# Moving the fourth x1 row tile of each dense group from VectorE to GpSimd, with a new pool_x semaphore and reworked dve_x counts

A Trainium2 kernel in raw Bass, reviewed for correctness before it was run.

## The reference

~~~python
import numpy as np
import jax
import jax.numpy as jnp
def _softmax(x, axis=-1):
    return jax.nn.softmax(x, axis=axis)
def _gelu(x):
    return jax.nn.gelu(x, approximate=True)
def _silu(x):
    return jax.nn.silu(x)
def _sigmoid(x):
    return jax.nn.sigmoid(x)
def _layernorm(x, axis=-1, eps=1e-05):
    m = jnp.mean(x, axis=axis, keepdims=True)
    v = jnp.var(x, axis=axis, keepdims=True)
    return (x - m) / jnp.sqrt(v + eps)
def _scatter_add(tgt, idx, src, axis=0):
    return tgt.at[idx].add(src)
def _segment_sum(src, seg, n):
    return jax.ops.segment_sum(src, seg, n)
kernel_name = 'mk_gnn_resnorm_d2_gnn_r64_18499d'
def setup_inputs(seed: int=0):
    np.random.seed(seed)
    _w = jnp.asarray
    def _rec_inputs():
        import jax
        import jax.numpy as jnp
        _gk = jax.random.key(seed)
        x = -0.000202 + 1 * jax.random.normal(jax.random.fold_in(_gk, 1), (50000, 128), jnp.float32)
        src = jax.random.randint(jax.random.fold_in(_gk, 2), (12500,), 0, 50000, jnp.int32)
        dst = jnp.minimum((50000 * jax.random.uniform(jax.random.fold_in(_gk, 3), (12500,)) ** 2.0).astype(jnp.int32), 49999)
        _o = jnp.argsort(dst, stable=True)
        src = src[_o]
        dst = dst[_o]
        edge_type_16 = jax.random.randint(jax.random.fold_in(_gk, 12), (12500,), 0, 16, jnp.int32)
        edge_weight = jax.random.uniform(jax.random.fold_in(_gk, 13), (12500,), jnp.float32, 0.0, 0.999998)
        return (x, src, dst, edge_type_16, edge_weight)
    x, src, dst, edge_type_16, edge_weight = _rec_inputs()
    def _L0_gnn_setup():
        import jax, jax.numpy as jnp
        import numpy as np
        N = 50000
        E = 9375
        C_IN = 128
        C_OUT = 128
        LN_EPS = 1e-05
        def layer_norm(h, gamma, beta):
            mu = jnp.mean(h, axis=-1, keepdims=True)
            var = jnp.var(h, axis=-1, keepdims=True)
            return (h - mu) * jax.lax.rsqrt(var + LN_EPS) * gamma + beta
        key = jax.random.key(seed)
        ks = jax.random.split(key, 8)
        x = jax.random.normal(ks[0], (N, C_IN), dtype=jnp.float32)
        edge_index = jax.random.randint(ks[1], (2, E), 0, N, dtype=jnp.int64)
        edge_weight = jax.random.uniform(ks[2], (E,), dtype=jnp.float32)
        lim1 = 1.0 / np.sqrt(C_IN)
        pool_w = jax.random.uniform(ks[3], (C_IN, C_IN), minval=-lim1, maxval=lim1, dtype=jnp.float32)
        pool_b = jax.random.uniform(ks[4], (C_IN,), minval=-lim1, maxval=lim1, dtype=jnp.float32)
        lim2 = 1.0 / np.sqrt(2 * C_IN)
        final_w = jax.random.uniform(ks[5], (2 * C_IN, C_OUT), minval=-lim2, maxval=lim2, dtype=jnp.float32)
        final_b = jax.random.uniform(ks[6], (C_OUT,), minval=-lim2, maxval=lim2, dtype=jnp.float32)
        return {'x': x, 'edge_index': edge_index, 'edge_weight': edge_weight, 'pool_w': pool_w, 'pool_b': pool_b, 'ln_pool_g': jnp.ones((C_IN,), jnp.float32), 'ln_pool_b': jnp.zeros((C_IN,), jnp.float32), 'final_w': final_w, 'final_b': final_b, 'ln_final_g': jnp.ones((C_OUT,), jnp.float32), 'ln_final_b': jnp.zeros((C_OUT,), jnp.float32), 'coeff_raw': jnp.float32(0.5)}
    _L0_gnn_all = _L0_gnn_setup()
    _L0_gnn_in = {k: v for k, v in _L0_gnn_all.items() if k in ('pool_w', 'pool_b', 'ln_pool_g', 'ln_pool_b', 'final_w', 'final_b', 'ln_final_g', 'ln_final_b', 'coeff_raw')}
    del _L0_gnn_all
    def _L1_gnn_setup():
        import jax, jax.numpy as jnp
        import numpy as np
        N = 100000
        E = 25000
        IN_CH = 128
        OUT_CH = 128
        NUM_REL = 16
        NUM_BASES = 8
        key = jax.random.key(seed)
        k1, k2, k3, k4, k5, k6 = jax.random.split(key, 6)
        x = jax.random.normal(k1, (N, IN_CH), dtype=jnp.float32)
        edge_index = jax.random.randint(k2, (2, E), 0, N, dtype=jnp.int64)
        edge_type = jax.random.randint(k3, (E,), 0, NUM_REL, dtype=jnp.int64)
        wscale = np.sqrt(6.0 / (IN_CH + OUT_CH)).astype(np.float32)
        weight = jax.random.uniform(k4, (NUM_BASES + 1, IN_CH, OUT_CH), dtype=jnp.float32, minval=-wscale, maxval=wscale)
        cscale = np.sqrt(6.0 / (NUM_REL + NUM_BASES)).astype(np.float32)
        comp = jax.random.uniform(k5, (NUM_REL, NUM_BASES), dtype=jnp.float32, minval=-cscale, maxval=cscale)
        bias = jnp.zeros((OUT_CH,), dtype=jnp.float32)
        return {'x': x, 'weight': weight, 'comp': comp, 'bias': bias, 'edge_index': edge_index, 'edge_type': edge_type, 'num_nodes': N}
    _L1_gnn_all = _L1_gnn_setup()
    _L1_gnn_in = {k: v for k, v in _L1_gnn_all.items() if k in ('weight', 'comp', 'bias')}
    del _L1_gnn_all
    return {'x': x, 'src': src, 'dst': dst, 'edge_type_16': edge_type_16, 'edge_weight': edge_weight, 'L0_gnn_pool_w': _L0_gnn_in['pool_w'], 'L0_gnn_pool_b': _L0_gnn_in['pool_b'], 'L0_gnn_ln_pool_g': _L0_gnn_in['ln_pool_g'], 'L0_gnn_ln_pool_b': _L0_gnn_in['ln_pool_b'], 'L0_gnn_final_w': _L0_gnn_in['final_w'], 'L0_gnn_final_b': _L0_gnn_in['final_b'], 'L0_gnn_ln_final_g': _L0_gnn_in['ln_final_g'], 'L0_gnn_ln_final_b': _L0_gnn_in['ln_final_b'], 'L0_gnn_coeff_raw': _L0_gnn_in['coeff_raw'], 'L1_gnn_weight': _L1_gnn_in['weight'], 'L1_gnn_comp': _L1_gnn_in['comp'], 'L1_gnn_bias': _L1_gnn_in['bias']}
def reference(x, src, dst, edge_type_16, edge_weight, L0_gnn_pool_w, L0_gnn_pool_b, L0_gnn_ln_pool_g, L0_gnn_ln_pool_b, L0_gnn_final_w, L0_gnn_final_b, L0_gnn_ln_final_g, L0_gnn_ln_final_b, L0_gnn_coeff_raw, L1_gnn_weight, L1_gnn_comp, L1_gnn_bias):
    import jax
    import jax.numpy as jnp
    def _L0_gnn_ref(x, edge_index, edge_weight, pool_w, pool_b, ln_pool_g, ln_pool_b, final_w, final_b, ln_final_g, ln_final_b, coeff_raw):
        import jax, jax.numpy as jnp
        import numpy as np
        N = 50000
        E = 9375
        C_IN = 128
        C_OUT = 128
        LN_EPS = 1e-05
        def layer_norm(h, gamma, beta):
            mu = jnp.mean(h, axis=-1, keepdims=True)
            var = jnp.var(h, axis=-1, keepdims=True)
            return (h - mu) * jax.lax.rsqrt(var + LN_EPS) * gamma + beta
        src, dst = (edge_index[0], edge_index[1])
        coeff = jax.nn.softplus(coeff_raw)
        edge_features = x[src] * (1.0 + coeff * edge_weight[:, None])
        pooled = edge_features @ pool_w + pool_b
        pooled = jax.nn.relu(layer_norm(pooled, ln_pool_g, ln_pool_b))
        aggregate = jax.ops.segment_max(pooled, dst, num_segments=x.shape[0])
        aggregate = jnp.maximum(aggregate, 0.0)
        h = jnp.concatenate([x, aggregate], axis=-1)
        h = h @ final_w + final_b
        return jax.nn.relu(layer_norm(h, ln_final_g, ln_final_b))
    def _L1_gnn_ref(x, weight, comp, bias, edge_index, edge_type, num_nodes):
        import jax, jax.numpy as jnp
        import numpy as np
        N = 100000
        E = 25000
        IN_CH = 128
        OUT_CH = 128
        NUM_REL = 16
        NUM_BASES = 8
        src = edge_index[0]
        dst = edge_index[1]
        num_bases = comp.shape[1]
        coeff = comp[edge_type]
        msg = x[src]
        aggs = [jax.ops.segment_sum(msg * coeff[:, b:b + 1], dst, num_segments=num_nodes) for b in range(num_bases)]
        agg = jnp.stack(aggs, axis=1)
        deg = jax.ops.segment_sum(jnp.ones((src.shape[0],), dtype=x.dtype), dst, num_segments=num_nodes)
        agg = agg / jnp.maximum(deg, 1.0)[:, None, None]
        feat = jnp.concatenate([agg.reshape(num_nodes, -1), x], axis=1)
        out = feat @ weight.reshape(-1, weight.shape[-1]) + bias
        return out
    edge_index = jnp.stack([src, dst])
    x = _layernorm(x + _L0_gnn_ref(x, edge_index, edge_weight, L0_gnn_pool_w, L0_gnn_pool_b, L0_gnn_ln_pool_g, L0_gnn_ln_pool_b, L0_gnn_final_w, L0_gnn_final_b, L0_gnn_ln_final_g, L0_gnn_ln_final_b, L0_gnn_coeff_raw), axis=-1)
    x = _layernorm(x + _L1_gnn_ref(x, L1_gnn_weight, L1_gnn_comp, L1_gnn_bias, edge_index, edge_type_16, 50000), axis=-1)
    return x
_drawn_inputs = setup_inputs
def setup_inputs(seed=0):
    import zlib
    import numpy as np
    out = dict(_drawn_inputs(seed))
    spreads = {'L0_gnn_ln_pool_g': (1.0, 0.2),
     'L0_gnn_ln_pool_b': (0.0, 0.62),
     'L0_gnn_ln_final_g': (1.0, 0.2),
     'L0_gnn_ln_final_b': (0.0, 0.1),
     'L1_gnn_bias': (0.0, 0.1)}
    factors = {'edge_weight': 8.0, 'L0_gnn_pool_b': 5.554}
    for name, (base, spread) in spreads.items():
        noise = np.random.default_rng([zlib.crc32(name.encode()), seed]).standard_normal(out[name].shape)
        drawn = base * np.exp(spread * noise) if base else spread * noise
        out[name] = jnp.asarray(drawn.astype(out[name].dtype))
    for name, factor in factors.items():
        out[name] = (out[name] * factor).astype(out[name].dtype)
    return out
~~~

## The kernel before

This version passed the check below.

Parts that the change does not touch are left out, as marked.

~~~python
from contextlib import ExitStack
from functools import partial
import concourse.bass as bass
from concourse import mybir
P = 128
CH = 4
SRC = CH
NB = 8
REL = 16
PARTS = 3
LN_EPS = 1e-5
SKIP = 1 << 20
SLOTS = 4
TYPE_TILES = 8
LINE_BLOCKS = 4
GATHER_SLOTS = 4
OUT_LAG = 5
UNIT = 4
LEAD = 5
PAIR = 2
LATE = 8
COEF_SLOTS = 3
MASK_TILES = 14
APART_TILES = 7
APART = -3.0e38
ALU = mybir.AluOpType
ACT = mybir.ActivationFunctionType
# ... lines 28 to 32 left out
AX_X = mybir.AxisListType.X
# ... lines 34 to 48 left out
def gnn_kernel(nc, x, src_cols, dst_cols, dst_next_cols, dst_rows, dst_prev_rows, type_line,
               weight_cols, pool_w, pool_b, ln_pool_g, ln_pool_b, final_w, final_b, ln_final_g, ln_final_b,
               coeff_raw, weight, comp, bias, out):
    N, D = x.shape
    TILES = src_cols.shape[1]
    EP = TILES * P
    ROWS = CH * P
    DENSE = -(-N // ROWS)
    TAIL = (N - (DENSE - 1) * ROWS) // CH
    EDGE = -(-TILES // CH)
    GROUPS = DENSE + EDGE
    LAST_TILES = TILES - (EDGE - 1) * CH
    PAIRS = TILES // PAIR
    BLOCKS = -(-TILES // TYPE_TILES)
    LINES = -(-BLOCKS // LINE_BLOCKS)
    LINE_STEP = EDGE // 6
    TYPE_STEP = GROUPS - 13
    EDGE_ORDER = DENSE + 6
    DEGREES = TYPE_STEP - 5
    assert TILES % MASK_TILES == 0
    assert DENSE == TILES and D == P and (N - (DENSE - 1) * ROWS) % CH == 0 and TILES % PAIR == 0
    LAST_A = GROUPS + 6
    UNITS = -(-TILES // UNIT)
    LAST_C = UNITS + 2
    x1_table = nc.dram_tensor("x1_table", [N + EP, D], F32).ap()
    mask_line = nc.dram_tensor("mask_line", [1, TILES * P], U8).ap()
    apart_line = nc.dram_tensor("apart_line", [1, TILES * P], BF16).ap()
    x_dst_table = nc.dram_tensor("x_dst_table", [P, TILES * D], F32).ap()
    coef_line = nc.dram_tensor("coef_line", [TILES, NB, P], F32).ap()
    with ExitStack() as ctx:
        def sb(name, shape, dt=F32):
            return ctx.enter_context(nc.sbuf_tensor(name, shape, dt))
        def sem(name):
            return ctx.enter_context(nc.semaphore(name))
# ... lines 83 to 147 left out
        out_tiles = work[:, 2 * UNIT:2 * UNIT + SLOTS * UNIT, :]
        seg = agg_now[0:TILES, :, :, :].rearrange("p b c d -> p (b c) d")
        prod = agg_all[:, 0:2 * NB * UNIT, :].rearrange("p (b m t) d -> p b m t d", b=2, m=NB)
        sums = agg_now[:, :, 0:UNIT, :]
        y_rows = work[:, 0:2 * UNIT, :].rearrange("p (b t) d -> p b t d", b=2)
        ps = ctx.enter_context(nc.psum_tensor("ps", [P, 8, 512], F32))
        def banks(a, n):
            return ps[:, a:a + n, :].rearrange("p b n -> p (b n)")
        XT, H = banks(0, 2), [banks(2, 1), banks(3, 1)]
        VT, HE, PT = banks(4, 1), ps[:, 5, 0:D], ps[:, 5, D:2 * D]
        Y = [banks(6, 1), banks(7, 1)]
        HALF = NB // 2
        DT = banks(1, 1)
        GT, GX, MT, ST = banks(4, 1), [banks(k, 1) for k in (4, 5, 0, 1)], [banks(2, 1), banks(3, 1)], [banks(6, 1), banks(7, 1)]
        TY = banks(5, 1)
        names = ("first_in", "pool_in", "rest_in", "coeff_in", "e_weight_in", "vectors_in", "bases_in", "rows_of_dst_in", "index_in", "edges_in", "mask_made", "mask_stored",
                 "types_in", "comp_in", "types_cast", "types_t", "onehot_made", "onehot_pe", "onehot_copied", "line_pe", "line_made", "const_ready", "ident_ready", "scat_ready",
                 "setup_dve", "bases_dve", "base_sums", "bases_ready", "soft_dve", "soft_act", "pe_a", "act_a", "pe_b", "pe_e", "act_h", "dve_q", "act_q",
                 "dve_t", "dve_te", "pool_b", "apart_stored", "agg_ready", "act_e", "scaled", "e_ready", "dve_v", "dve_x", "act_x", "dve_o", "pe_c", "pe_cp", "act_c", "dve_scan", "pe_d",
                 "act_y", "act_o", "dve_own", "deg_dve", "deg_pe", "root_centred", "col_sums", "root_ready", "c_own", "pe_g", "act_g",
                 "dve_prod", "pe_m", "dve_y", "dve_sum", "pe_s", "dve_r", "act_r", "act_out")
        S = {n: sem(n) for n in names}
        def sems(name, n):
            return [sem(f"{name}{j}") for j in range(n)]
        rows_in, dst_in, src_in = sems("rows_in", SLOTS), sems("dst_in", SLOTS), sems("src_in", SLOTS)
        dst_stored = sems("dst_stored", SLOTS)
        x1_stored, x1_scattered, out_stored = sems("x1_stored", 2), sems("x1_scattered", LEAD), sems("out_stored", 2)
        x1_in, out_scattered = sems("x1_in", GATHER_SLOTS), sems("out_scattered", SLOTS)
        line_stored, coefs_in = sems("line_stored", LINES), sems("coefs_in", COEF_SLOTS)
        masks_in, apart_in = sems("masks_in", TILES // MASK_TILES), sems("apart_in", 2)
        full = (DENSE - 1) * ROWS
        x_groups, x1_groups, out_groups = (
            t[0:full, :].rearrange("(g p c) d -> g p (c d)", p=P, c=CH) for t in (x, x1_table, out))
        x_tail, x1_tail, out_tail = (t[full:N, :].rearrange("(p c) d -> p (c d)", c=CH) for t in (x, x1_table, out))
        W_TOP, W_POOL, W_BOT, W_ROOT, W_BASE = 0, 1, 2, 3, 4
        GAM_F, BET_F, GAM_P, BET_P = 3, 4, 5, 6
        N_CONST = 10
        X1_ACT = CH - 1
        def tiles_in(q):
            return min(UNIT, TILES - q * UNIT)
# ... lines 188 to 197 left out
        RES, TOP, ROOT, EDG = 0, CH, 2 * CH, 3 * CH
        def cols(a, b):
            return slice(a * D, b * D)
        def is_group(c, k):
            return 0 <= c - k < GROUPS
        def is_dense(c, k):
            return 0 <= c - k < DENSE
        def is_tile(c, k):
            return 0 <= c - LATE - k < TILES
        def since(c, first, every):
            assert (c - first) % every == 0
            return (c - first) // every
        def x1_tile(g, m):
            return x1[:, g % 2, m, :] if g < DENSE else agg_all[:, (g - DENSE) * CH + m, :]
        block = ctx.enter_context(nc.Block(no_gpsimd_drain=True))
        @block.sync
        def _(sp):
# ... lines 215 to 244 left out
            def coef_load(q):
# ... lines 246 to 250 left out
                sp.dma_start(coefs[:, q % COEF_SLOTS, :, :, :].rearrange("p t b e -> p (t b e)"),
                             coef_line[q * PAIR:(q + 1) * PAIR].rearrange("(o t) b e -> o (t b e)", o=1)
                             .broadcast_to([P, PAIR * NB * P])).then_inc(coefs_in[q % COEF_SLOTS], 16)
            def step(s):
                c = s
                b = c % 2
                if c == 2:
                    sp.wait_ge(S["mask_made"], 2)
                    sp.dma_start(apart_line.rearrange("o (t e) -> (o t) e", e=P), apart_rows[:, :]).then_inc(S["apart_stored"], 16)
                    sp.dma_start(mask_line.rearrange("o (t e) -> (o t) e", e=P), same_rows[:, :]).then_inc(S["mask_stored"], 16)
                if c == 4:
                    sp.wait_ge(S["apart_stored"], 16)
                    apart_load(0)
                    sp.wait_ge(S["mask_stored"], 16)
# ... lines 265 to 269 left out
                if is_tile(c, -1):
# ... lines 271 to 273 left out
                    sp.dma_start(x_dst_table[:, bass.ds(t * D, D)], x_dst[:, slot, :]).then_inc(dst_stored[slot], 16)
                if DENSE <= c + 1 < GROUPS:
                    tiles = min((c + 2 - DENSE) * CH, TILES)
                    for j in range(SLOTS):
                        sp.wait_ge(dst_stored[j], 16 * len(range(j, tiles, SLOTS)))
                if is_group(c, -1) and c + 1 >= SLOTS:
                    sp.wait_ge(S["dve_v"], s - 2)
                    load(c + 1)
                k = since_apart(c)
                if k is not None:
                    apart_load(k)
                if c == 24:
                    sp.dma_start(w_cen[:, W_BASE:W_BASE + NB, :], weight[0:NB].rearrange("b k n -> k b n")) \
                        .then_inc(S["bases_in"], 16)
                if c == 26:
                    sp.dma_start(types_i[:, :], type_line.rearrange("o (t e) -> (o t) e", e=P)) \
                        .then_inc(S["types_in"], 16)
                    sp.wait_ge(S["const_ready"], N_CONST)
                if 28 <= c < 28 + TYPE_TILES:
                    k = c - 28
                    sp.dma_start(comp_blocks[k * REL:(k + 1) * REL, k * NB:(k + 1) * NB], comp) \
                        .then_inc(S["comp_in"], 16)
                if is_dense(c, 4):
                    sp.wait_ge(S["act_x"], s - 3)
                    sp.wait_ge(S["dve_x"], s - 3)
                    b_ = x1[:, b, :, :].rearrange("p c d -> p (c d)")
                    tail = c - 4 == DENSE - 1
                    sp.dma_start(x1_tail if tail else x1_groups[s - 4], b_[0:TAIL] if tail else b_) \
                        .then_inc(x1_stored[b], 16)
                if is_dense(c, 7):
                    sp.wait_ge(S["dve_o"], s - 6)
                    b_ = outb[:, b, :, :].rearrange("p c d -> p (c d)")
                    tail = c - 7 == DENSE - 1
                    sp.dma_start(out_tail if tail else out_groups[s - 7], b_[0:TAIL] if tail else b_) \
                        .then_inc(out_stored[b], 16)
                r = line_of(c, 5)
                if r is not None:
                    sp.wait_ge(S["line_made"], r + 1)
                    for j, k in enumerate(blocks_of(r)):
                        n = tiles_of(k)
                        sp.dma_start(coef_line[k * TYPE_TILES:k * TYPE_TILES + n].rearrange("t b e -> (t b) e"),
                                     line_rows[0:n * NB, r % 2, j * P:(j + 1) * P]).then_inc(line_stored[r], 16)
                if 0 <= c - TYPE_STEP - 10 < COEF_SLOTS:
# ... lines 317 to 322 left out
        def _(pool):
# ... lines 324 to 341 left out
            last_node = pool.to_reg(N - 1)
            def indirect(*args):
                return pool.indirect_dma_start(*args, bounds_check=last_node, oob_is_err=False)
            def by(columns, t):
                return bass.IndirectOffsetOnAxis(ap=columns[:, t:t + 1].bitcast(U32), axis=0)
            def gather(rows_of, table, columns, t):
                return pool.indirect_dma_start(rows_of, None, table, by(columns, t))
            def gather_src(t):
                slot = t % SLOTS
                gather(rows[:, slot, SRC, :], x[:, :], src_i, t).then_inc(src_in[slot], 16)
            def gather_dst(t):
                slot = t % SLOTS
                indirect(x_dst[:, slot, :], None, x[:, :], by(dst_i, t)).then_inc(dst_in[slot], 16)
            def scale_src(t):
                slot = t % SLOTS
                pool.wait_ge(src_in[slot], 16 * (t // SLOTS + 1))
                r = rows[:, slot, SRC, :]
                pool.tensor_tensor(r, r, e_scale[:, t:t + 1].broadcast_to([P, D]), ALU.mult).then_inc(S["scaled"], 1)
            def step(s):
                b = s % 2
                if s == 3:
                    pool.wait_ge(S["vectors_in"], 16 * 4)
                if is_dense(s, 3):
                    pool.wait_ge(S["dve_t"], s - 2)
                    h = hn[:, (s - 3) % SLOTS, :, :]
                    pool.tensor_tensor(h, h, vec_raw[:, BET_F:BET_F + 1, :].broadcast_to([P, CH, D]),
                                       ALU.add).then_inc(S["pool_b"], 1)
                if is_tile(s, -3):
                    t = s + 3 - LATE
                    if t >= SLOTS:
                        pool.wait_ge(dst_stored[t % SLOTS], 16 * since(t, t % SLOTS, SLOTS))
                    gather_dst(t)
                if is_tile(s, -1):
                    if s + 1 == LATE:
                        pool.wait_ge(S["e_ready"], 1)
                    scale_src(s + 1 - LATE)
                if is_tile(s, -3):
                    need(pool, S["pe_a"], s)
                    gather_src(s + 3 - LATE)
                if is_group(s, 4) and not is_dense(s, 4):
                    d = s - 4 - DENSE
                    n = LAST_TILES if s - 4 == GROUPS - 1 else CH
                    if d == 0:
                        pool.wait_ge(S["scat_ready"], 1)
                        for j in range(2):
                            pool.wait_ge(x1_stored[j], 16 * (DENSE // 2))
                    pool.wait_ge(S["act_x"], s - 3)
                    pool.wait_ge(S["dve_x"], s - 3)
                    for m in range(n):
                        pool.indirect_dma_start(x1_table[:, :], by(scat_x, d * CH + m), x1_tile(s - 4, m), None) \
                            .then_inc(x1_scattered[d % LEAD], 16)
            for s in range(LAST_A + 1):
                step(s)
            for j in range(LEAD):
                tiles = sum(min(CH, TILES - d * CH) for d in range(j, EDGE, LEAD))
                pool.wait_ge(x1_scattered[j], 16 * tiles)
            for j in range(2):
                pool.wait_ge(out_stored[j], 16 * (DENSE // 2))
            def gather_x1(q):
                slot = q % GATHER_SLOTS
                for n in range(tiles_in(q)):
                    gather(gathered[:, slot * UNIT + n, :], x1_table[0:N, :], src_i, q * UNIT + n) \
                        .then_inc(x1_in[slot], 16)
            for q in range(GATHER_SLOTS - 1):
                gather_x1(q)
            def step_c(s):
# ... lines 408 to 414 left out
                        indirect(out[:, :], by(scat_i, done * UNIT + n), out_tiles[:, done % SLOTS * UNIT + n, :], None) \
                            .then_inc(out_scattered[done % SLOTS], 16)
            for s in range(UNITS + OUT_LAG):
                step_c(s)
            for j in range(SLOTS):
                pool.wait_ge(out_scattered[j], 16 * sum(tiles_in(q) for q in range(j, UNITS, SLOTS)))
        @block.tensor
        def _(pe):
            pe.wait_ge(S["ident_ready"], 1)
            pe.wait_ge(S["const_ready"], N_CONST)
            def step(s):
                c = s
                slot, b = c % SLOTS, c % 2
                if c == 5:
                    pe.wait_ge(S["root_ready"], 2)
                def turned():
                    if is_group(c, 5):
                        pe.wait_ge(S["act_x"], s - 4)
                        pe.wait_ge(S["dve_x"], s - 4)
                        need(pe, S["act_c"], s - 5)
                        for m in range(CH):
                            last = pe.transpose(VT[:, cols(m, m + 1)], x1_tile(c - 5, m), ident[:, :])
                        last.then_inc(S["pe_c"], 1)
                def root_bias():
                    if is_group(c, 6):
                        if is_dense(c, 8):
                            pe.wait_ge(S["dve_o"], s - 7)
                        elif c >= 8:
                            pe.wait_ge(S["act_o"], s - 7 - DENSE)
                        pe.matmul(Y[b], ones3[:, :], root_bias3[:, :], start=True, stop=False, skip_group_check=True)
                def rooted():
                    if is_group(c, 6):
                        pe.wait_ge(S["act_c"], s - 5)
                        for m in range(CH):
                            last = pe.matmul(Y[b][:, cols(m, m + 1)], x1T[:, b, m, :], w_cen[:, W_ROOT, :],
                                             start=False, stop=True, skip_group_check=True)
                        last.then_inc(S["pe_d"], 1)
                def rows_turned():
                    if is_group(c, 0):
                        need(pe, S["act_a"], s)
                        pe.wait_ge(rows_in[slot], 16 * since(c + SLOTS, slot, SLOTS))
                        if is_tile(c, 0):
                            pe.wait_ge(S["scaled"], s + 1 - LATE)
                        for m in range(CH + 1 if is_tile(c, 0) else CH):
                            last = pe.transpose(XT[:, cols(m, m + 1)], rows[:, slot, m, :], ident[:, :])
                        last.then_inc(S["pe_a"], 1)
                def first_bias():
                    if c == 1:
                        pe.wait_ge(S["setup_dve"], 1)
                    if is_group(c, 1):
                        need(pe, S["dve_t"], s - 2)
                        if is_group(c, 3) and not is_dense(c, 3):
                            pe.wait_ge(S["dve_v"], s - 2)
                        pe.matmul(H[1 - b], ones3[:, :], bias3[:, :], start=True, stop=False, skip_group_check=True)
                def first_layer():
                    if is_group(c, 1):
                        pe.wait_ge(S["act_a"], s)
                        if not is_dense(c, 1):
                            pe.wait_ge(S["agg_ready"], c - DENSE)
                        for m in range(CH):
                            last = pe.matmul(H[1 - b][:, cols(m, m + 1)], xT[:, 1 - b, m, :], w_cen[:, W_TOP, :],
                                             start=False, stop=is_dense(c, 1), skip_group_check=True)
                            if not is_dense(c, 1):
                                last = pe.matmul(H[1 - b][:, cols(m, m + 1)], agg_all[:, (c - 1 - DENSE) * CH + m, :],
                                                 w_cen[:, W_BOT, :], start=False, stop=True, skip_group_check=True)
                        last.then_inc(S["pe_b"], 1)
                def pooled_turned():
                    if is_tile(c, 4):
                        pe.wait_ge(S["dve_scan"], s - LATE - 3)
                    if is_tile(c, 2):
                        pe.wait_ge(S["dve_te"], s - LATE - 1)
                    if is_tile(c, 3):
                        pe.wait_ge(S["dve_te"], s - LATE - 2)
                        pe.transpose(PT, pooled[:, 1 - b, :], ident[:, :]).then_inc(S["pe_cp"], 1)
                def pooled_layer():
                    if is_tile(c, 2):
                        pe.wait_ge(S["dve_te"], s - LATE - 1)
                    if is_tile(c, 4):
                        pe.wait_ge(S["dve_scan"], s - LATE - 3)
                    if is_tile(c, 1):
                        if c == LATE + 1:
# ... lines 496 to 517 left out
                if c == TYPE_STEP:
                    pe.wait_ge(S["types_cast"], 1)
                    pe.wait_ge(S["dve_scan"], TILES)
                    pe.transpose(TY[:, 0:TILES], types_f[:, :], ident[0:TILES, 0:TILES]).then_inc(S["types_t"], 1)
                r = line_of(c, 0)
# ... lines 523 to 567 left out
            pe.wait_ge(S["deg_dve"], 4)
            pe.wait_ge(S["dve_o"], DENSE)
            pe.wait_ge(S["dve_scan"], TILES)
            pe.wait_ge(S["dve_t"], GROUPS)
            pe.wait_ge(S["line_made"], LINES)
            pe.wait_ge(S["act_a"], GROUPS)
# ... lines 574 to 608 left out
        def _(act):
            vectors = (final_b, bias, pool_b, ln_final_g, ln_final_b, ln_pool_g, ln_pool_b)
            def vector_in(v, landed):
                act.dma_start(vec_raw[:, v, :], vectors[v].broadcast_to([P, D])).then_inc(landed, 16)
            act.dma_start(soft[:, 0:1], coeff_raw.broadcast_to([P, 1])).then_inc(S["coeff_in"], 16)
            vector_in(0, S["first_in"])
            vector_in(1, S["rest_in"])
# ... lines 616 to 627 left out
            def later_loads():
                act.dma_start(dst_n[:, :], dst_next_cols).then_inc(S["edges_in"], 16)
            def step(s):
                c = s
                b = c % 2
                def squared(bank, kind):
                    for m in range(CH):
                        last = nc.scalar.activation(junk[:, kind * CH + m, :], bank[:, cols(m, m + 1)], ACT.Square,
                                                    accum_out=power[:, b, 1, TOP + kind * CH + m:TOP + kind * CH + m + 1])
                    return last
                def turned():
                    if is_group(c, 5):
                        act.wait_ge(S["pe_c"], s - 4)
                        need(act, S["pe_d"], s - 6)
                        nc.scalar.copy(x1T[:, 1 - b, :, :].rearrange("p c d -> p (c d)"), VT).then_inc(S["act_c"], 1)
                def roots():
                    if 2 <= c <= GROUPS + 3:
                        act.wait_ge(S["dve_q"], s - 1)
                        if is_group(c, 5):
                            act.wait_ge(S["act_x"], s - 4)
                        nc.scalar.activation(st[:, 7, :], st[:, 6, :], ACT.Sqrt, scale=float(D)).then_inc(S["act_q"], 1)
                def rooted():
                    if is_dense(c, 6):
                        act.wait_ge(S["pe_d"], s - 5)
                        squared(Y[b], 1).then_inc(S["act_y"], 1)
                    elif is_group(c, 6):
                        act.wait_ge(S["pe_d"], s - 5)
                        if c - 6 - DENSE == EDGE - 4:
                            act.wait_ge(S["onehot_pe"], LINES)
                        nc.scalar.copy(y_root[:, bass.ds((s - 6 - DENSE) * CH * D, CH * D)], Y[b]) \
                            .then_inc(S["act_o"], 1)
                def first_layer():
                    if is_group(c, 4):
                        act.wait_ge(S["act_q"], s - 1)
                        if is_dense(c, 4):
                            need(act, S["pe_c"], s - 5)
                        else:
                            act.wait_ge(S["pe_b"], s - 3)
                        if is_dense(c, 4) and is_dense(c, 6):
                            act.wait_ge(x1_stored[b], 16 * since(c, 4 + b, 2))
                        for m in range(X1_ACT):
                            last = nc.scalar.activation(x1_tile(c - 4, m), hn[:, (c - 4) % SLOTS, m, :], ACT.Copy,
                                                        scale=st[:, 7, RES + m:RES + m + 1])
                        last.then_inc(S["act_x"], 1)
                def squares():
                    if is_group(c, 1):
                        act.wait_ge(S["pe_b"], s)
                        squared(H[1 - b], 0).then_inc(S["act_h"], 1)
                def pooled_squares():
                    if is_tile(c, 1):
                        act.wait_ge(S["pe_e"], s - LATE)
                        nc.scalar.activation(junk[:, 2 * CH, :], HE, ACT.Square, accum_out=power[:, b, 1, EDG:EDG + 1]) \
                            .then_inc(S["act_e"], 1)
                def rows_turned():
                    if is_group(c, 0):
# ... lines 683 to 689 left out
                def aggregates():
                    if is_group(c, 0) and not is_dense(c, 0):
                        d = c - DENSE
                        upto = min((d + 1) * CH, TILES)
                        act.wait_ge(S["dve_scan"], min(upto + 1, TILES))
                        if d == 0:
                            act.wait_ge(S["vectors_in"], 16 * 4)
                        line = agg_line[:, d * CH * P:upto * P]
                        nc.scalar.activation(line, line, ACT.Relu, bias=edge_beta[:, 0:1]).then_inc(S["agg_ready"], 1)
                aggregates()
                if c < EDGE_ORDER:
# ... lines 701 to 716 left out
                if r is not None:
                    act.wait_ge(S["line_pe"], r + 1)
                    if r == 0:
                        for j in range(2):
                            act.wait_ge(out_stored[j], 16 * (DENSE // 2))
                    if r >= 2:
                        act.wait_ge(line_stored[r - 2], 16 * len(blocks_of(r - 2)))
# ... lines 724 to 731 left out
            def step_c(s):
                c = s
                if 0 <= c - 3 < UNITS:
                    q = c - 3
                    act.wait_ge(S["dve_r"], q + 1)
                    need(act, S["act_out"], q)
                    nc.scalar.activation(st[:, 7, 0:UNIT], st[:, 6, 0:UNIT], ACT.Sqrt, scale=float(D)).then_inc(S["act_r"], 1)
                    act.wait_ge(S["act_r"], q + 1)
                    if q >= SLOTS:
# ... lines 741 to 748 left out
        def _(dve):
# ... lines 750 to 778 left out
            def edge_scale():
# ... lines 780 to 782 left out
                dve.tensor_scalar(e_scale[:, :], e_weight[:, :], soft[:, 5:6], 1.0, ALU.mult, ALU.add) \
                    .then_inc(S["e_ready"], 1)
            def mask():
                dve.wait_ge(S["rows_of_dst_in"], 16 * 2)
# ... lines 787 to 803 left out
            def runs_in_rows():
# ... lines 805 to 807 left out
                own.link(dve.memset(deg[:, 0:1], 0.0))
                dve.tensor_tensor_scan(pos, deg, deg, 0.0, ALU.mult, ALU.add).then_inc(S["deg_dve"], 1)
            def bottom_and_root():
                dve.wait_ge(S["rest_in"], 16 * 3)
# ... lines 812 to 820 left out
            def root_bias():
                own.need(own.count)
                own.link(dve.tensor_copy(bias_rows(0, 1)[:, 0, :], vec_cen[0:PARTS, 1, :]))
                dve.tensor_copy(root_bias3[:, :].rearrange("p (c d) -> p c d", c=CH),
                                split_bias(1).broadcast_to([PARTS, CH, D])).then_inc(S["root_ready"], 1)
            def root_without_mean():
                dve.wait_ge(S["col_sums"], 1)
                root = w_cen[:, W_ROOT, :]
                dve.scalar_tensor_tensor(root, GT[:, 0:D], -1.0 / D, root, ALU.mult, ALU.add).then_inc(S["root_ready"], 1)
            def tile_ends():
                dve.wait_ge(S["deg_pe"], 1)
                own.mark(dve.tensor_scalar(carry[:, 0, 0:TILES], DT[0:1, 0:TILES], 1.0, None, ALU.add))
                own.link(dve.tensor_copy(carry[:, 1, 0:TILES], DT[0:1, P:P + TILES]))
                dve.tensor_tensor_scan(carry[:, 2, 1:TILES], carry[:, 1, 0:TILES - 1], carry[:, 0, 0:TILES - 1], 0.0,
                                       ALU.mult, ALU.add).then_inc(S["deg_dve"], 1)
            def inverse_degrees():
                dve.wait_ge(S["deg_pe"], 2)
# ... lines 838 to 860 left out
            def bases_without_mean(h):
                dve.wait_ge(S["base_sums"], h + 1)
                half = w_cen[:, W_BASE + h * NB // 2:W_BASE + (h + 1) * NB // 2, :].rearrange("p m d -> p (m d)")
                dve.scalar_tensor_tensor(half, DT, -1.0 / D, half, ALU.mult, ALU.add).then_inc(S["bases_ready"], 1)
            def edge_columns():
                pool_weights()
# ... lines 867 to 911 left out
            def step(s):
# ... lines 913 to 924 left out
                def residual():
                    if fresh:
                        if is_dense(c, 3):
                            dve.wait_ge(S["pool_b"], s - 2)
                        h = hn[:, (c - 3) % SLOTS, :, :].rearrange("p c d -> p (c d)")
                        dve.scalar_tensor_tensor(h, h if is_dense(c, 3) else H[1 - b], 0.0,
                                                 rows[:, (c - 3) % SLOTS, 0:CH, :].rearrange("p c d -> p (c d)"),
                                                 ALU.max, ALU.add).then_inc(S["dve_v"], 1)
                if stats:
                    own.need(first)
                    spread_at = spread(RES, TOP)
                residual()
                def variances():
# ... lines 938 to 943 left out
                    if is_tile(c, 2):
                        dve.wait_ge(S["act_e"], s - LATE - 1)
                    own.need(spread_at)
                    return variance(RES, EDG + 1, 1 - b)
                def inverses(at):
                    if stats:
                        own.need(at)
                        dve.reciprocal(st[:, 6, :], st[:, 5, :]).then_inc(S["dve_q"], 1)
                def scanned():
                    if is_tile(c, 4):
                        t = c - LATE - 4
                        if t % APART_TILES == 0:
                            dve.wait_ge(apart_in[t // APART_TILES % 2], 16 * (t // APART_TILES // 2 + 1))
                        dve.wait_ge(S["pe_cp"], t + 1)
                        need(dve, S["dve_scan"], t)
                        before = 0.0 if t == 0 else agg_line[:, bass.ds(t * P - 1, 1)]
                        dve.tensor_tensor_scan(agg_line[:, bass.ds(t * P, P)],
                                               apart[:, t // APART_TILES % 2, bass.ds(t % APART_TILES * P, P)],
                                               PT, before, ALU.add, ALU.max).then_inc(S["dve_scan"], 1)
                def roots_ready():
                    if stats:
                        dve.wait_ge(S["act_q"], s - 1)
                def pooled_scaled():
                    if is_tile(c, 2):
                        need(dve, S["pe_cp"], s - LATE - 3)
                        dve.scalar_tensor_tensor(pooled[:, b, :], HE, st[:, 7, EDG:EDG + 1],
                                                 vec_raw[:, GAM_P, :], ALU.mult, ALU.mult).then_inc(S["dve_te"], 1)
                def scaled():
                    if is_group(c, 2):
                        for m in range(CH):
                            h = H[b][:, cols(m, m + 1)]
                            last = dve.scalar_tensor_tensor(hn[:, (c - 2) % SLOTS, m, :] if is_dense(c, 2) else h, h,
                                                            st[:, 7, TOP + m:TOP + m + 1], vec_raw[:, GAM_F, :],
                                                            ALU.mult, ALU.mult)
                            if m < CH - 1:
                                own.mark(last)
                        last.then_inc(S["dve_t"], 1)
                def dense_out():
                    if is_dense(c, 7):
                        if c >= 9:
                            dve.wait_ge(out_stored[b], 16 * since(c, 8 - b, 2))
                        dve.tensor_tensor(outb[:, b, :, :], Y[1 - b].rearrange("p (c d) -> p c d", c=CH),
                                          st[:, 7, ROOT:ROOT + CH].unsqueeze(2).broadcast_to([P, CH, D]), ALU.mult) \
                            .then_inc(S["dve_o"], 1)
                def edge_beta_added():
                    if is_group(c, 2) and not is_dense(c, 2):
                        h = H[b].rearrange("p (c d) -> p c d", c=CH)
                        dve.wait_ge(S["dve_t"], s - 1)
                        own.mark(dve.tensor_tensor(
                            h, h, vec_raw[:, BET_F:BET_F + 1, :].broadcast_to([P, CH, D]), ALU.add))
                def first_layer():
                    if is_group(c, 4):
                        if is_dense(c, 4):
                            need(dve, S["pe_c"], s - 5)
                        else:
                            dve.wait_ge(S["pe_b"], s - 3)
                        if is_dense(c, 4) and is_dense(c, 6):
                            dve.wait_ge(x1_stored[b], 16 * since(c, 4 + b, 2))
                        for m in range(X1_ACT, CH):
                            last = dve.tensor_scalar(x1_tile(c - 4, m), hn[:, (c - 4) % SLOTS, m, :],
                                                     st[:, 7, RES + m:RES + m + 1], None, ALU.mult)
                            if m < CH - 1:
                                own.mark(last)
                        last.then_inc(S["dve_x"], 1)
                def residual_ready():
                    if fresh:
                        own.need(read_at)
                        dve.wait_ge(S["dve_v"], s - 2)
                if c < EDGE_ORDER:
                    at = variances()
                    residual_ready()
                    stats_of(0)
                    inverses(at)
                    scanned()
                    stats_of(1)
                    roots_ready()
                    scaled()
                    pooled_scaled()
                    first_layer()
# ... lines 1023 to 1025 left out
                    edge_beta_added()
                else:
                    residual_ready()
                    stats_of(0)
# ... lines 1030 to 1051 left out
            def step_c(s):
# ... lines 1053 to 1097 left out
                if last_unit:
                    own.need(at)
                    need(dve, S["act_r"], q)
                    dve.reciprocal(st[:, 6, 0:n_q], st[:, 5, 0:n_q]).then_inc(S["dve_r"], 1)
                for j in range(1, UNIT // PAIR):
                    product(1, j)
# ... lines 1104 to 1116 left out
def kernel(x, src, dst, edge_type_16, edge_weight, L0_gnn_pool_w, L0_gnn_pool_b, L0_gnn_ln_pool_g,
# ... lines 1118 to 1123 left out
    N, E = x.shape[0], src.shape[0]
# ... lines 1125 to 1146 left out
    for name, a in arrays.items():
# ... lines 1148 to 1150 left out
        aps[name] = nc.dram_tensor(f"in_{name}", a.shape, mybir.dt.from_np(a.dtype), kind="ExternalInput").ap()
    aps["out"] = nc.dram_tensor("out_rows", x.shape, F32, kind="ExternalOutput").ap()
# ... lines 1153 to 1156 left out
~~~

## The change

In each dense group, ScalarE scales three of the four normalised row tiles into `x1` and VectorE scales the fourth. The change gives that fourth tile to GpSimd through `fourth_x1`, to take work off VectorE in the dense phase. A new semaphore `pool_x` tells the x1 store, the PE transposes and the next square root that the tile is done. `dve_x` now counts only the edge groups, so its waits are shifted by `DENSE`.

~~~diff
--- before.py
+++ after.py
@@ -162,9 +162,9 @@
         TY = banks(5, 1)
         names = ("first_in", "pool_in", "rest_in", "coeff_in", "e_weight_in", "vectors_in", "bases_in", "rows_of_dst_in", "index_in", "edges_in", "mask_made", "mask_stored",
                  "types_in", "comp_in", "types_cast", "types_t", "onehot_made", "onehot_pe", "onehot_copied", "line_pe", "line_made", "const_ready", "ident_ready", "scat_ready",
                  "setup_dve", "bases_dve", "base_sums", "bases_ready", "soft_dve", "soft_act", "pe_a", "act_a", "pe_b", "pe_e", "act_h", "dve_q", "act_q",
-                 "dve_t", "dve_te", "pool_b", "apart_stored", "agg_ready", "act_e", "scaled", "e_ready", "dve_v", "dve_x", "act_x", "dve_o", "pe_c", "pe_cp", "act_c", "dve_scan", "pe_d",
+                 "dve_t", "dve_te", "pool_b", "apart_stored", "agg_ready", "act_e", "scaled", "e_ready", "dve_v", "dve_x", "pool_x", "act_x", "dve_o", "pe_c", "pe_cp", "act_c", "dve_scan", "pe_d",
                  "act_y", "act_o", "dve_own", "deg_dve", "deg_pe", "root_centred", "col_sums", "root_ready", "c_own", "pe_g", "act_g",
                  "dve_prod", "pe_m", "dve_y", "dve_sum", "pe_s", "dve_r", "act_r", "act_out")
         S = {n: sem(n) for n in names}
         def sems(name, n):
@@ -294,9 +294,9 @@
                     sp.dma_start(comp_blocks[k * REL:(k + 1) * REL, k * NB:(k + 1) * NB], comp) \
                         .then_inc(S["comp_in"], 16)
                 if is_dense(c, 4):
                     sp.wait_ge(S["act_x"], s - 3)
-                    sp.wait_ge(S["dve_x"], s - 3)
+                    sp.wait_ge(S["pool_x"], s - 3)
                     b_ = x1[:, b, :, :].rearrange("p c d -> p (c d)")
                     tail = c - 4 == DENSE - 1
                     sp.dma_start(x1_tail if tail else x1_groups[s - 4], b_[0:TAIL] if tail else b_) \
                         .then_inc(x1_stored[b], 16)
@@ -356,12 +356,23 @@
                 slot = t % SLOTS
                 pool.wait_ge(src_in[slot], 16 * (t // SLOTS + 1))
                 r = rows[:, slot, SRC, :]
                 pool.tensor_tensor(r, r, e_scale[:, t:t + 1].broadcast_to([P, D]), ALU.mult).then_inc(S["scaled"], 1)
+            def fourth_x1(s):
+                c, b = s, s % 2
+                if is_dense(c, 4):
+                    pool.wait_ge(S["act_q"], s - 1)
+                    need(pool, S["pe_c"], s - 5)
+                    if is_dense(c, 6):
+                        pool.wait_ge(x1_stored[b], 16 * since(c, 4 + b, 2))
+                    pool.tensor_tensor(x1_tile(c - 4, X1_ACT), hn[:, (c - 4) % SLOTS, X1_ACT, :],
+                                       st[:, 7, RES + X1_ACT:RES + X1_ACT + 1].broadcast_to([P, D]), ALU.mult) \
+                        .then_inc(S["pool_x"], 1)
             def step(s):
                 b = s % 2
                 if s == 3:
                     pool.wait_ge(S["vectors_in"], 16 * 4)
+                fourth_x1(s)
                 if is_dense(s, 3):
                     pool.wait_ge(S["dve_t"], s - 2)
                     h = hn[:, (s - 3) % SLOTS, :, :]
                     pool.tensor_tensor(h, h, vec_raw[:, BET_F:BET_F + 1, :].broadcast_to([P, CH, D]),
@@ -385,9 +396,9 @@
                         pool.wait_ge(S["scat_ready"], 1)
                         for j in range(2):
                             pool.wait_ge(x1_stored[j], 16 * (DENSE // 2))
                     pool.wait_ge(S["act_x"], s - 3)
-                    pool.wait_ge(S["dve_x"], s - 3)
+                    pool.wait_ge(S["dve_x"], s - 3 - DENSE)
                     for m in range(n):
                         pool.indirect_dma_start(x1_table[:, :], by(scat_x, d * CH + m), x1_tile(s - 4, m), None) \
                             .then_inc(x1_scattered[d % LEAD], 16)
             for s in range(LAST_A + 1):
@@ -429,9 +440,12 @@
                     pe.wait_ge(S["root_ready"], 2)
                 def turned():
                     if is_group(c, 5):
                         pe.wait_ge(S["act_x"], s - 4)
-                        pe.wait_ge(S["dve_x"], s - 4)
+                        if is_dense(c, 5):
+                            pe.wait_ge(S["pool_x"], s - 4)
+                        else:
+                            pe.wait_ge(S["dve_x"], s - 4 - DENSE)
                         need(pe, S["act_c"], s - 5)
                         for m in range(CH):
                             last = pe.transpose(VT[:, cols(m, m + 1)], x1_tile(c - 5, m), ident[:, :])
                         last.then_inc(S["pe_c"], 1)
@@ -642,8 +656,10 @@
                         nc.scalar.copy(x1T[:, 1 - b, :, :].rearrange("p c d -> p (c d)"), VT).then_inc(S["act_c"], 1)
                 def roots():
                     if 2 <= c <= GROUPS + 3:
                         act.wait_ge(S["dve_q"], s - 1)
+                    if is_dense(c, 5):
+                        act.wait_ge(S["pool_x"], s - 4)
                         if is_group(c, 5):
                             act.wait_ge(S["act_x"], s - 4)
                         nc.scalar.activation(st[:, 7, :], st[:, 6, :], ACT.Sqrt, scale=float(D)).then_inc(S["act_q"], 1)
                 def rooted():
@@ -991,15 +1007,10 @@
                         dve.wait_ge(S["dve_t"], s - 1)
                         own.mark(dve.tensor_tensor(
                             h, h, vec_raw[:, BET_F:BET_F + 1, :].broadcast_to([P, CH, D]), ALU.add))
                 def first_layer():
-                    if is_group(c, 4):
-                        if is_dense(c, 4):
-                            need(dve, S["pe_c"], s - 5)
-                        else:
-                            dve.wait_ge(S["pe_b"], s - 3)
-                        if is_dense(c, 4) and is_dense(c, 6):
-                            dve.wait_ge(x1_stored[b], 16 * since(c, 4 + b, 2))
+                    if is_group(c, 4) and not is_dense(c, 4):
+                        dve.wait_ge(S["pe_b"], s - 3)
                         for m in range(X1_ACT, CH):
                             last = dve.tensor_scalar(x1_tile(c - 4, m), hn[:, (c - 4) % SLOTS, m, :],
                                                      st[:, 7, RES + m:RES + m + 1], None, ALU.mult)
                             if m < CH - 1:
~~~

## The check

The check is the build for the chip, then a run in the instruction-level simulator with its race detector on. The run must end, and the outputs must be finite and agree with the reference within bounds. The ways it can end:

A. it passes
B. a data race: two accesses to the same memory (SBUF, PSUM or DRAM) that nothing orders, a PSUM bank conflict among them
C. a semaphore race: a wait that different increments can meet, or an increment or clear that is not ordered with a wait and can change what the wait sees
D. deadlock or hang: instructions wait on each other for ever, whether the build finds the cycle, the simulator stops, or the run times out
E. NaN or inf turns up in an output or on the way
F. wrong values: finite, but they differ from the reference by more than the check allows
G. a read of memory that was never written or still holds another tile's data, or an access out of bounds
H. the build refuses the kernel: no space, an operand or instruction that the hardware rules do not allow, or a check of the builder such as low-precision accumulation
I. the chip stops the program with an error

## The review, before the run

**ScalarE `roots`, emission of the square root.** The new line `if is_dense(c, 5):` stands at the same level as `if 2 <= c <= GROUPS + 3:`. The lines below it keep their old, deeper indentation. The `act_x` wait and the `ACT.Sqrt` with `.then_inc(S["act_q"], 1)` therefore now belong to `is_dense(c, 5)`. The outer condition governs only the `dve_q` wait.

- Before, `act_q` rose once per step for c = 2 to GROUPS + 3, so it stood at s-1 after step s.
- Now it rises only for c = 5 to DENSE + 4, so steps 2, 3 and 4 give nothing, nor do the last steps.

Every consumer still assumes s-1. At step 2 VectorE issues its reciprocal (`dve_q` = 1), then `roots_ready` waits `act_q >= 1`. The other engines then stop:

- VectorE never reaches `scaled`, so `dve_t` stays 0.
- PE at c = 3 needs `dve_t >= 1` before writing `H[1 - b]`, so `pe_b` stops at 2.
- ScalarE cannot pass step 3, because `squares` wants `pe_b >= 3`. Even without that, its own `first_layer` at c = 4 wants `act_q >= 3`. The first remaining Sqrt, at c = 5, wants `dve_q >= 4`.
- GpSimd at s = 3 waits `dve_t >= 1`.
- SP at c = 3 waits `dve_v >= 1`.

Nothing outstanding can raise any of these. All five engines stand still.

**GpSimd order in `step`.** Suppose the indentation were repaired. `fourth_x1(s)` is called before the `pool_b` addition of the same step.

- At s = 4 it waits `act_q >= 3`, which is ScalarE's step-4 root.
- That root waits `dve_q >= 3`, which is VectorE's step-4 reciprocal.
- VectorE calls `residual()` before `inverses(at)`, and `residual()` waits `pool_b >= s - 2` = 2.
- `pool_b` = 2 is GpSimd's step-4 addition, queued behind `fourth_x1(4)`.

This is a second, independent closed ring. The old code had no such edge, because GpSimd did not wait on `act_q` in the dense phase.

**x1 buffer.** `fourth_x1` keeps both old guards, `need(pool, S["pe_c"], s - 5)` and `x1_stored[b]` from the third use on. The parity assertion in `since(c, 4 + b, 2)` holds. SP waits on both `act_x` and `pool_x` before storing. Safe.

**hn slot.** Group g is read at step g+4, and VectorE rewrites the slot at step g+6. With the root emitted as intended, its `pool_x >= s - 4` wait would reach VectorE through `act_q`. Safe in design.

**st[:, 7].** The root of step s would wait for the GpSimd read of step s-1 (`pool_x` = s-4). The count is right.

**Counts of pool_x and dve_x.** Dense group g makes `pool_x` = g+1. SP at g+4 asks s-3 and PE at g+5 asks s-4, both equal to g+1. Edge group DENSE+d makes `dve_x` = d+1. GpSimd's s-3-DENSE and PE's s-4-DENSE both equal d+1. Correct in the lines shown.

**Operands.** The `[P, 1]` value broadcast to `[P, D]` follows the form already used in `scale_src`. All operands of `fourth_x1` are in SBUF, so the rule in the Trainium skill's "PSUM — Partial Sum Buffer" that GpSimd cannot touch PSUM is respected. Dtypes are unchanged and the product is the same fp32 multiply.

**Uninitialised reads and races.** Everything that reads `st[:, 7]` sits behind an `act_q` wait, so the stop comes before any stale or unwritten read. No unordered access to the changed buffers is reachable before step 3.

**Least trust:** the body of `roots`, then the place of `fourth_x1(s)` ahead of the `pool_b` addition.

Chances: A 1%, B 1%, C 1%, D 94%, E 0.5%, F 0.5%, G 1%, H 1%, I 0%.

Forecast: D.

## The result

The version deadlocked.

~~~text
DeadlockException: Deadlock detected!
simulate(): machine quiescent with 35 timeline(s) still parked — deadlock:
  core 0 I-12225: parked on SemWait { wait: SyncWait { sync_type: semaphore, id: 136, ant_name: Some("act_q"), wait_mode: sem_ge_imm, wait_value: Some(1), wait_reg: None }, receive_overhead_ns: 7 }
  core 0 I-12226: parked on DeviceAcquire { device: Engine { engine: DVE, component: WAIT_STAGE }, role: OTHER, parts: DeviceParts { mask: 65535, mode: 0 } }
  core 0 I-12227: parked on DeviceAcquire { device: Engine { engine: DVE, component: WAIT_STAGE }, role: OTHER, parts: DeviceParts { mask: 65535, mode: 0 } }
  core 0 I-12228: parked on DeviceAcquire { device: Engine { engine: DVE, component: WAIT_STAGE }, role: OTHER, parts: DeviceParts { mask: 65535, mode: 0 } }
  core 0 I-12230: parked on DeviceAcquire { device: Engine { engine: DVE, component: WAIT_STAGE }, role: OTHER, parts: DeviceParts { mask: 65535, mode: 0 } }
  core 0 I-12232: parked on DeviceAcquire { device: Engine { engine: DVE, component: WAIT_STAGE }, role: OTHER, parts: DeviceParts { mask: 65535, mode: 0 } }
  core 0 I-12234: parked on DeviceAcquire { device: Engine { engine: DVE, component: WAIT_STAGE }, role: OTHER, parts: DeviceParts { mask: 65535, mode: 0 } }
  core 0 I-12236: parked on DeviceAcquire { device: Engine { engine: DVE, component: WAIT_STAGE }, role: OTHER, parts: DeviceParts { mask: 65535, mode: 0 } }
  core 0 I-1319: parked on SemWait { wait: SyncWait { sync_type: semaphore, id: 137, ant_name: Some("dve_t"), wait_mode: sem_ge_imm, wait_value: Some(1), wait_reg: None }, receive_overhead_ns: 35 }
  core 0 I-1321: parked on DeviceAcquire { device: Engine { engine: Pool, component: WAIT_STAGE }, role: OTHER, parts: DeviceParts { mask: 65535, mode: 0 } }
  core 0 I-1323: parked on DeviceAcquire { device: Engine { engine: Pool, component: WAIT_STAGE }, role: OTHER, parts: DeviceParts { mask: 65535, mode: 0 } }
  core 0 I-1325: parked on DeviceAcquire { device: Engine { engine: Pool, component: WAIT_STAGE }, role: OTHER, parts: DeviceParts { mask: 65535, mode: 0 } }
  core 0 I-1327: parked on DeviceAcquire { device: Engine { engine: Pool, component: WAIT_STAGE }, role: OTHER, parts: DeviceParts { mask: 65535, mode: 0 } }
  core 0 I-1328: parked on DeviceAcquire { device: Engine { engine: Pool, component: WAIT_STAGE }, role: OTHER, parts: DeviceParts { mask: 65535, mode: 0 } }
  core 0 I-3514: parked on DeviceAcquire { device: Engine { engine: PE, component: WAIT_STAGE }, role: OTHER, parts: DeviceParts { mask: 65535, mode: 0 } }
[cut]
~~~

## The repair

A later version passed the same check. Against the failing version:

~~~diff
--- before.py
+++ after.py
@@ -365,36 +365,36 @@
                     if is_dense(c, 6):
                         pool.wait_ge(x1_stored[b], 16 * since(c, 4 + b, 2))
                     pool.tensor_tensor(x1_tile(c - 4, X1_ACT), hn[:, (c - 4) % SLOTS, X1_ACT, :],
                                        st[:, 7, RES + X1_ACT:RES + X1_ACT + 1].broadcast_to([P, D]), ALU.mult) \
                         .then_inc(S["pool_x"], 1)
             def step(s):
                 b = s % 2
                 if s == 3:
                     pool.wait_ge(S["vectors_in"], 16 * 4)
-                fourth_x1(s)
                 if is_dense(s, 3):
                     pool.wait_ge(S["dve_t"], s - 2)
                     h = hn[:, (s - 3) % SLOTS, :, :]
                     pool.tensor_tensor(h, h, vec_raw[:, BET_F:BET_F + 1, :].broadcast_to([P, CH, D]),
                                        ALU.add).then_inc(S["pool_b"], 1)
                 if is_tile(s, -3):
                     t = s + 3 - LATE
                     if t >= SLOTS:
                         pool.wait_ge(dst_stored[t % SLOTS], 16 * since(t, t % SLOTS, SLOTS))
                     gather_dst(t)
                 if is_tile(s, -1):
                     if s + 1 == LATE:
                         pool.wait_ge(S["e_ready"], 1)
                     scale_src(s + 1 - LATE)
                 if is_tile(s, -3):
                     need(pool, S["pe_a"], s)
                     gather_src(s + 3 - LATE)
+                fourth_x1(s)
                 if is_group(s, 4) and not is_dense(s, 4):
                     d = s - 4 - DENSE
                     n = LAST_TILES if s - 4 == GROUPS - 1 else CH
                     if d == 0:
                         pool.wait_ge(S["scat_ready"], 1)
                         for j in range(2):
                             pool.wait_ge(x1_stored[j], 16 * (DENSE // 2))
                     pool.wait_ge(S["act_x"], s - 3)
                     pool.wait_ge(S["dve_x"], s - 3 - DENSE)
@@ -651,20 +651,20 @@
                     return last
                 def turned():
                     if is_group(c, 5):
                         act.wait_ge(S["pe_c"], s - 4)
                         need(act, S["pe_d"], s - 6)
                         nc.scalar.copy(x1T[:, 1 - b, :, :].rearrange("p c d -> p (c d)"), VT).then_inc(S["act_c"], 1)
                 def roots():
                     if 2 <= c <= GROUPS + 3:
                         act.wait_ge(S["dve_q"], s - 1)
-                    if is_dense(c, 5):
-                        act.wait_ge(S["pool_x"], s - 4)
+                        if is_dense(c, 5):
+                            act.wait_ge(S["pool_x"], s - 4)
                         if is_group(c, 5):
                             act.wait_ge(S["act_x"], s - 4)
                         nc.scalar.activation(st[:, 7, :], st[:, 6, :], ACT.Sqrt, scale=float(D)).then_inc(S["act_q"], 1)
                 def rooted():
                     if is_dense(c, 6):
                         act.wait_ge(S["pe_d"], s - 5)
                         squared(Y[b], 1).then_inc(S["act_y"], 1)
                     elif is_group(c, 6):
                         act.wait_ge(S["pe_d"], s - 5)
~~~

## Which parts matter

Each of these was run through the same check:

- only the part of the repair at lines 374 to 374 (from `fourth_x1(s)`) of the failing version: deadlocked, as before
- only the part of the repair at lines 392 to 392 (from `if is_group(s, 4) and not is_dense(s, 4):`) of the failing version: deadlocked, as before
- only the part of the repair at lines 660 to 661 (from `if is_dense(c, 5):`) of the failing version: deadlocked, as before
- the repair without its part at lines 374 to 374 (from `fourth_x1(s)`) of the failing version: deadlocked, as before
- the repair without its part at lines 392 to 392 (from `if is_group(s, 4) and not is_dense(s, 4):`) of the failing version: deadlocked, as before
- the repair without its part at lines 660 to 661 (from `if is_dense(c, 5):`) of the failing version: deadlocked, as before

## Why

Two separate deadlocks are in the change. The run stopped at the first.

**First: `roots` in the ScalarE block.** The new `if is_dense(c, 5):` stands level with `if 2 <= c <= GROUPS + 3:`, so the deeper lines below it belong to it. That takes in `nc.scalar.activation(st[:, 7, :], st[:, 6, :], ACT.Sqrt, scale=float(D)).then_inc(S["act_q"], 1)`. The old guard issued a root at c = 2 to GROUPS + 3. The new guard issues one only at c = 5 to DENSE + 4, while `act.wait_ge(S["dve_q"], s - 1)` is still issued from c = 2.

Counting the steps:

- VectorE, step 2: `inverses(at)` comes before `roots_ready()` in code order. The reciprocal brings `dve_q` to 1, then `dve.wait_ge(S["act_q"], s - 1)` asks for 1. The tool shows this as the wait on `act_q` with value 1.
- ScalarE, step 2: `dve_q >= 1` is met, but no root follows. The first root is at c = 5, and before it in program order stands the c = 3 wait for `dve_q >= 2`.
- `dve_q` = 2 comes from VectorE's step-3 reciprocal, which stands behind the parked step-2 wait. The ring closes on two engines.

VectorE's `scaled()` follows `roots_ready()`, so `dve_t` stays 0. GpSimd's step-3 wait asks for `dve_t >= 1`, which is the other semaphore wait in the printed part of the message.

**Second: `fourth_x1(s)` ahead of the `pool_b` addition.** The failing run never reaches it, because GpSimd stops at step 3, where `is_dense(3, 4)` is false. With the roots restored, step 4 goes as follows:

- GpSimd first waits for `act_q >= 3`; its `pool_b` addition comes after that.
- `act_q` = 3 is ScalarE's step-4 root, which waits for `dve_q >= 3`.
- `dve_q` = 3 is VectorE's step-4 reciprocal. In code order `residual()` comes before it, with `dve.wait_ge(S["pool_b"], s - 2)`, that is 2.
- `pool_b` = 2 is the GpSimd addition standing behind the first wait.

**What the repair does.** Lines 660 to 661 indent the `pool_x` wait under the outer condition, so every root is issued again. Lines 374 and 392 are one move. The `pool_b` addition now goes first, so VectorE and ScalarE can produce `act_q` = 3 before GpSimd asks for it. Both cure a real cycle.

The part runs agree:

- Lines 660 to 661 alone still deadlock, so the order on GpSimd is enough to stop the kernel.
- The repair without lines 660 to 661 still deadlocks, so the missing roots are enough too.
- Without line 374, the early call and its ring remain.
- Without line 392, `fourth_x1` is never called, so `pool_x` stays 0 under the waits of SP, PE and ScalarE. That is lost work, not the original fault.
- Line 374 alone and line 392 alone leave the roots broken, so they say nothing about order.

The repair leaves the `dve_x` shift by `DENSE` and the `pool_x` waits of SP and PE unchanged, and the repaired version passed. They have no part in the fault.

**Not settled.** The messages of the part runs are not printed, so the second ring is counted from code; the definition of `fresh` is among the lines left out. The repair also puts the call behind the gathers. Placing it directly after the `pool_b` addition would break the same ring by this count (not run).

## On a chip

The kernel would hang on a chip as well, because both rings are made of the kernel's own semaphore waits, not of a checker's rule. This rests on the code and on the Trainium skill: "Trainium Architecture — The Big Picture" has each engine run its own instruction stream, synchronised only through semaphores, and "Debugging Trainium Hangs" names an unsatisfiable set of waits as a cause of a hang. No chip run is shown.

## The review in hindsight

The forecast D and its cause were right. The deciding step was reading the block structure rather than the apparent purpose: the review states that the `act_x` wait and the Sqrt "therefore now belong to `is_dense(c, 5)`". From there it recounted `act_q` and named `roots_ready` waiting `act_q >= 1` at step 2 and GpSimd waiting `dve_t >= 1` at s = 3. Both waits appear in the tool message with those values.

It then asked what would happen "Suppose the indentation were repaired" and found the step-4 ring through `pool_b`. The run with only lines 660 to 661 repaired still deadlocks, which agrees with that, though its message is not printed.

One thing could have been shorter. To hold ScalarE it went through PE and `pe_b >= 3`. The c = 3 wait for `dve_q >= 2` inside `roots` itself closes the ring between VectorE and ScalarE alone. The argument given also holds, so this is no error.

## What to carry to other kernels

When a condition is inserted above existing lines, check which `if` now owns each line below it, then recount every semaphore raised there over the whole trip range against its waits. When work moves to another engine, list the new waits that engine takes on and follow each back through the producers' program order to see whether it needs something the engine issues later in the same step. After finding one deadlock, suppose it repaired and trace on: here either fault alone was enough to stop the kernel.
